# Per-trip guards on the overflow-tile loop of all five engines

A Trainium2 kernel in raw Bass, reviewed for correctness before it was run.

## The reference

~~~python
import numpy as np
import jax
import jax.numpy as jnp
def _softmax(x, axis=-1):
    return jax.nn.softmax(x, axis=axis)
def _gelu(x):
    return jax.nn.gelu(x, approximate=True)
def _silu(x):
    return jax.nn.silu(x)
def _sigmoid(x):
    return jax.nn.sigmoid(x)
def _layernorm(x, axis=-1, eps=1e-05):
    m = jnp.mean(x, axis=axis, keepdims=True)
    v = jnp.var(x, axis=axis, keepdims=True)
    return (x - m) / jnp.sqrt(v + eps)
def _scatter_add(tgt, idx, src, axis=0):
    return tgt.at[idx].add(src)
def _segment_sum(src, seg, n):
    return jax.ops.segment_sum(src, seg, n)
kernel_name = 'mk_xattn_ffn_d1_seqx_r4_12f050'
def setup_inputs(seed: int=0):
    np.random.seed(seed)
    _w = jnp.asarray
    def _rec_inputs():
        import jax
        import jax.numpy as jnp
        _rk = jax.random.key(seed)
        x = 0.000341 + 1 * jax.random.normal(jax.random.fold_in(_rk, 1), (8, 256, 512), jnp.float32)
        _lenS = 256 - jax.random.randint(jax.random.fold_in(_rk, 7), (8,), 0, max(1, 256 // 4) + 1, jnp.int32)
        _lenS2 = 256 - jax.random.randint(jax.random.fold_in(_rk, 8), (8,), 0, max(1, 256 // 4) + 1, jnp.int32)
        _ctx_2048P = jax.random.normal(jax.random.fold_in(_rk, 11), (8, 16, 512), jnp.float32)
        _ctx_2048c = jax.random.dirichlet(jax.random.fold_in(_rk, 511), 0.3 * jnp.ones((16,), jnp.float32), (8, 256))
        _ctx_2048t = jnp.einsum('bsk,bkd->bsd', _ctx_2048c, _ctx_2048P)
        _ctx_2048t = _ctx_2048t * jax.lax.rsqrt(jnp.mean(jnp.square(_ctx_2048t)) + 1e-12) * 0.953939
        ctx_2048 = -1.47943e-05 + 1.00017 * (_ctx_2048t + 0.3 * jax.random.normal(jax.random.fold_in(_rk, 611), (8, 256, 512), jnp.float32))
        return (x, ctx_2048)
    x, ctx_2048 = _rec_inputs()
    def _L0_xattn_setup():
        import jax, jax.numpy as jnp
        import numpy as np
        def _wkv(time_decay, time_first, k, v):
            w = -jnp.exp(time_decay)
            u = time_first
            B, T, C = k.shape
            aa = jnp.zeros((B, C), dtype=k.dtype)
            bb = jnp.zeros((B, C), dtype=k.dtype)
            pp = jnp.full((B, C), -1e+38, dtype=k.dtype)
            def step(carry, kv_t):
                aa, bb, pp = carry
                kt, vt = kv_t
                ww = u + kt
                q = jnp.maximum(pp, ww)
                e1 = jnp.exp(pp - q)
                e2 = jnp.exp(ww - q)
                y_t = (e1 * aa + e2 * vt) / (e1 * bb + e2)
                ww2 = pp + w
                q2 = jnp.maximum(ww2, kt)
                e1b = jnp.exp(ww2 - q2)
                e2b = jnp.exp(kt - q2)
                new_carry = (e1b * aa + e2b * vt, e1b * bb + e2b, q2)
                return (new_carry, y_t)
            ks = jnp.transpose(k, (1, 0, 2))
            vs = jnp.transpose(v, (1, 0, 2))
            _, ys = jax.lax.scan(step, (aa, bb, pp), (ks, vs))
            return jnp.transpose(ys, (1, 0, 2))
        key = jax.random.key(seed)
        k1, k2, k3, k4 = jax.random.split(key, 4)
        B, T, C = (8, 256, 512)
        return {'batch_size': B, 'seq_len': T, 'embedding_dim': C, 'time_decay': jax.random.normal(k1, (C,), dtype=jnp.float32), 'time_first': jax.random.normal(k2, (C,), dtype=jnp.float32), 'k': jax.random.normal(k3, (B, T, C), dtype=jnp.float32), 'v': jax.random.normal(k4, (B, T, C), dtype=jnp.float32)}
    _L0_xattn_all = _L0_xattn_setup()
    _L0_xattn_in = {k: v for k, v in _L0_xattn_all.items() if k in ('time_decay', 'time_first')}
    del _L0_xattn_all
    def _L0_ffn_setup():
        import jax, jax.numpy as jnp
        import numpy as np
        TOP_K = 2
        key = jax.random.key(seed)
        ks = jax.random.split(key, 5)
        B, S, D, M, E = (4, 512, 512, 512, 8)
        x = jax.random.normal(ks[0], (B, S, D), dtype=jnp.float32)
        gate_kernel = jax.random.normal(ks[1], (D, E), dtype=jnp.float32) / np.sqrt(D)
        wi_0 = jax.random.normal(ks[2], (E, D, M), dtype=jnp.float32) / np.sqrt(D)
        wi_1 = jax.random.normal(ks[3], (E, D, M), dtype=jnp.float32) / np.sqrt(D)
        wo = jax.random.normal(ks[4], (E, M, D), dtype=jnp.float32) / np.sqrt(M)
        return {'x': x, 'gate_kernel': gate_kernel, 'wi_0': wi_0, 'wi_1': wi_1, 'wo': wo}
    _L0_ffn_all = _L0_ffn_setup()
    _L0_ffn_in = {k: v for k, v in _L0_ffn_all.items() if k in ('gate_kernel', 'wi_0', 'wi_1', 'wo')}
    del _L0_ffn_all
    return {'x': x, 'ctx_2048': ctx_2048, 'L0_xattn_time_decay': _L0_xattn_in['time_decay'], 'L0_xattn_time_first': _L0_xattn_in['time_first'], 'L0_ffn_gate_kernel': _L0_ffn_in['gate_kernel'], 'L0_ffn_wi_0': _L0_ffn_in['wi_0'], 'L0_ffn_wi_1': _L0_ffn_in['wi_1'], 'L0_ffn_wo': _L0_ffn_in['wo']}
def reference(x, ctx_2048, L0_xattn_time_decay, L0_xattn_time_first, L0_ffn_gate_kernel, L0_ffn_wi_0, L0_ffn_wi_1, L0_ffn_wo):
    import jax
    import jax.numpy as jnp
    def _L0_xattn_ref(batch_size, seq_len, embedding_dim, time_decay, time_first, k, v):
        import jax, jax.numpy as jnp
        import numpy as np
        def _wkv(time_decay, time_first, k, v):
            w = -jnp.exp(time_decay)
            u = time_first
            B, T, C = k.shape
            aa = jnp.zeros((B, C), dtype=k.dtype)
            bb = jnp.zeros((B, C), dtype=k.dtype)
            pp = jnp.full((B, C), -1e+38, dtype=k.dtype)
            def step(carry, kv_t):
                aa, bb, pp = carry
                kt, vt = kv_t
                ww = u + kt
                q = jnp.maximum(pp, ww)
                e1 = jnp.exp(pp - q)
                e2 = jnp.exp(ww - q)
                y_t = (e1 * aa + e2 * vt) / (e1 * bb + e2)
                ww2 = pp + w
                q2 = jnp.maximum(ww2, kt)
                e1b = jnp.exp(ww2 - q2)
                e2b = jnp.exp(kt - q2)
                new_carry = (e1b * aa + e2b * vt, e1b * bb + e2b, q2)
                return (new_carry, y_t)
            ks = jnp.transpose(k, (1, 0, 2))
            vs = jnp.transpose(v, (1, 0, 2))
            _, ys = jax.lax.scan(step, (aa, bb, pp), (ks, vs))
            return jnp.transpose(ys, (1, 0, 2))
        assert seq_len <= 256
        return _wkv(time_decay, time_first, k, v)
    def _L0_ffn_ref(x, gate_kernel, wi_0, wi_1, wo):
        import jax, jax.numpy as jnp
        import numpy as np
        TOP_K = 2
        E = gate_kernel.shape[-1]
        gate_logits = jnp.einsum('bsd,de->bse', x, gate_kernel)
        top_k_weights, top_k_indices = jax.lax.top_k(gate_logits, TOP_K)
        top_k_weights = jax.nn.softmax(top_k_weights.astype(jnp.float32), axis=-1).astype(x.dtype)
        combine_w = jnp.sum(jax.nn.one_hot(top_k_indices, E, dtype=x.dtype) * top_k_weights[..., None], axis=-2)
        h0 = jnp.einsum('bsd,edm->bsem', x, wi_0)
        h1 = jnp.einsum('bsd,edm->bsem', x, wi_1)
        h = jax.nn.silu(h0) * h1 * combine_w[..., None]
        out = jnp.einsum('bsem,emd->bsd', h, wo)
        return out
    x = x + _L0_xattn_ref(8, 256, 512, L0_xattn_time_decay, L0_xattn_time_first, _layernorm(x, axis=-1), ctx_2048)
    x = x + _L0_ffn_ref(_layernorm(x, axis=-1), L0_ffn_gate_kernel, L0_ffn_wi_0, L0_ffn_wi_1, L0_ffn_wo)
    return x
_drawn_inputs = setup_inputs
def setup_inputs(seed=0):
    import zlib
    import numpy as np
    out = dict(_drawn_inputs(seed))
    spreads = {}
    factors = {}
    for name, (base, spread) in spreads.items():
        noise = np.random.default_rng([zlib.crc32(name.encode()), seed]).standard_normal(out[name].shape)
        drawn = base * np.exp(spread * noise) if base else spread * noise
        out[name] = jnp.asarray(drawn.astype(out[name].dtype))
    for name, factor in factors.items():
        out[name] = (out[name] * factor).astype(out[name].dtype)
    return out
~~~

## The kernel before

This version passed the check below.

Parts that the change does not touch are left out, as marked.

~~~python
from contextlib import ExitStack
import concourse.bass as bass
from concourse import mybir
P = 128
B, T, C = 8, 256, 512
NTOK = B * T
NT = NTOK // P
NC = C // P
GT = 4
NG = NT // GT
GW = GT * P
EX, M = 8, 512
NK = C // P
EPS = 1e-5
EXP_LN_SET = 6
CT = 5
CAP = CT * P
FT = CT // 2
PARTS = (slice(0, FT * P), slice(FT * P, CAP))
ENDS = tuple(CAP - P + n for n in (P, P // 2, P // 4, P // 8, 0))
JT = NT
OOB = NTOK
OV = max(n * min(JT - CT, JT) if 2 * n <= 4 else (2 * NTOK + n * (P - 1)) // P - CT * n
# ... lines 24 to 26 left out
ALU, ACT, AX = mybir.AluOpType, mybir.ActivationFunctionType, mybir.AxisListType
def build(nc, x, ctx, decay, first, gate_in, wi0, wi1, wo, out):
# ... lines 29 to 32 left out
    xn_rows = nc.dram_tensor("xn_rows", [NTOK, C], F32, kind="Internal").ap()
    table = nc.dram_tensor("table", [EX * NTOK, 2], I32, kind="Internal").ap()
    with ExitStack() as keep:
        def sb(name, shape, dt=F32, stack=keep):
            return stack.enter_context(nc.sbuf_tensor(name, shape, dt))
        def sem(name):
            return keep.enter_context(nc.semaphore(name))
# ... lines 40 to 65 left out
        X = sa("X", [P, NT, C])
        K = sa("K", [P, GT, C])
        V = sa("V", [P, GT, C])
# ... lines 69 to 76 left out
        Y = sa("Y", [P, NC, GW])
        XN = sa("XN", [P, GT, C])
        KT = sa("KT", [P, 2, GW])
# ... lines 80 to 129 left out
        bank = [keep.enter_context(nc.psum_tensor(f"bank{i}", [P, 512], F32)) for i in range(8)]
# ... lines 131 to 200 left out
        ROUTE_STEPS = 16
        def apart(engine):
            engine.sem_inc(waits_ended, 1)
        block = keep.enter_context(nc.Block())
        @block.sync
        def _(sp):
# ... lines 207 to 216 left out
            for m in range(3):
                sp.dma_start(raw[:, m, :, :], weights[m][0]).then_inc(raw_loaded[m], 16)
            def store(b):
                for j in range(GT):
                    t = b * GT + j
                    sp.wait_ge(x1_made, t + 3)
                    sp.dma_start(out_rows[bass.ds(t * P, P), :], X[:, t, :]).then_inc(x1_stored, 16)
                for j in range(GT):
                    t = b * GT + j
                    sp.wait_ge(xn_made, t + 1)
                    sp.dma_start(xn_rows[bass.ds(t * P, P), :], XN[:, j, :]).then_inc(xn_stored[j], 16)
                for j in range(GT):
                    sp.wait_ge(xn_stored[j], b * 16 + 16)
                sp.sem_inc(xn_free, 1)
            sp.wait_ge(v_turned, NC)
            sp.dma_start(V[:, :, :], v_in[:, GT:2 * GT, :]).then_inc(v_loaded, 16)
            with sp.Fori(1, NG - 1) as s:
                sp.wait_ge(v_turned, (s + 1) * NC)
                sp.dma_start(V[:, :, :], v_in[:, bass.ds((s + 1) * GT, GT), :]).then_inc(v_loaded, 16)
                store(s - 1)
            store(NG - 2)
            store(NG - 1)
            sp.wait_ge(rec_stored, 16 * 2 * GT * (NG + 1))
            sp.wait_ge(x1_stored, 16 * NT)
            sp.sem_inc(phase_a_done, 1)
            sp.dma_start(lists[:, 0:EX * JT, :], table.rearrange("(p n) w -> p n w", p=P)).then_inc(lists_loaded, 16)
            sp.wait_ge(xh_made, FT)
            with sp.Fori(1, EX) as e:
                for m in range(3):
                    sp.wait_ge(wl_made, (e - 1) * 3 * NK + NK * (m + 1))
                    sp.dma_start(raw[:, m, :, :], weights[m][e]).then_inc(raw_loaded[m], 16)
            sp.wait_ge(over_ready, 1)
            sp.wait_ge(fin_made, EX * CT + 2)
            over = sp.value_load(tiles_over[0:1, 0:1], min_val=0, max_val=OV)
            with sp.If(over > 0):
                with sp.Fori(0, OV) as k:
                    sp.wait_ge(o_fin, k + 1)
                    e = sp.value_load(over_expert[0:1, bass.ds(k, 1)], min_val=0, max_val=EX - 1)
                    for m in range(3):
                        sp.dma_start(raw[:, m, :, :], weights[m][e]).then_inc(o_w, 16)
        @block.gpsimd
        def _(pool):
            for s_, n in ((f2_made, 2), (vs_made, 2), (b_scanned, 2), (den_made, 2),
                          (first_made, 2), (y_made, 4), (y_turned, 1), (x1_made, 2), (kt_made, 2), (xn_free, 1),
                          (k_gate_done, 2), (k_gate_read, 1), (ranks_read, 1), (xg_turned, 2),
                          (xl_made, 2), (silu_made, 2),
                          (hm_made, 2), (out_done, 1), (fin_made, 2), (o_fin, 1)):
                pool.sem_inc(s_, n)
            pool.memset(ident[:, :], 0.0).then_inc(ident_made, 1)
            pool.wait_ge(ident_made, 1)
            pool.affine_select(out=ident[:, :], in_=ident[:, :], compare_op=ALU.not_equal, fill=1.0, base=0,
                               pattern=[[-1, P]], channel_multiplier=1).then_inc(ident_made, 1)
            pool.memset(before[:, :], 1.0).then_inc(const_made, 1)
            pool.memset(ones[:, :], 1.0)
            pool.memset(mean_of[:, :], 1.0 / C)
            pool.memset(blank[:, :, 0], OOB).then_inc(blank_made, 1)
            pool.memset(blank[:, :, 1], 0).then_inc(blank_made, 1)
            pool.memset(lists[:, EX * JT, 0:1], OOB)
            pool.memset(lists[:, EX * JT, 1:2], 0)
            pool.memset(rows[0][:, :, :], EX * NTOK).then_inc(row_init, 1)
            pool.memset(recs[0][:, :, :, :], 0).then_inc(row_init, 1)
            pool.iota(cum[:, :], [[NTOK // P, EX]], base=0, channel_multiplier=0,
                      allow_small_or_imprecise_dtypes=True)
            pool.memset(xg[:, :, :], 0.0).then_inc(b_cleared, 1)
# ... lines 281 to 289 left out
            def store_entries(n, last=0):
                row, rec = rows[last], recs[last]
                for i in n:
                    j, c = i // 2, i % 2
                    pool.indirect_dma_start(table, bass.IndirectOffsetOnAxis(ap=row[:, j, c:c + 1], axis=0),
                                            rec[:, j, c, :], None, bounds_check=last_entry,
                                            oob_is_err=False).then_inc(rec_stored, 16)
            last_entry, last_token = pool.to_reg(EX * NTOK - 1), pool.to_reg(NTOK - 1)
            def first_steps(s, c):
# ... lines 299 to 302 left out
            def unit(s, c, between=range(0)):
# ... lines 304 to 307 left out
                pool.wait_ge(y_made, un + 3)
                pool.tensor_tensor(gb, fb, vb, ALU.mult).then_inc(g2_made, 1)
                store_entries(between)
                pool.wait_ge(b_scanned, un + 3)
                fv = fb.rearrange("p (b t) -> p b t", t=T)[:, :, 1:T]
                sv = st_b[:, c % 2, :].rearrange("p (b t) -> p b t", t=T)[:, :, 1:T]
                pool.wait_ge(g2_made, un + 1)
                pool.tensor_tensor(fv, fv, sv, ALU.add).then_inc(den_made, 1)
            def group(s, stores, more):
                if stores:
# ... lines 318 to 345 left out
            def gather_x(p, i):
# ... lines 347 to 352 left out
                pool.indirect_dma_start(xg[:, i % 2, :], None, xn_rows,
                                        bass.IndirectOffsetOnAxis(ap=idx[:, r, j:j + 1], axis=0),
                                        bounds_check=last_token, oob_is_err=False).then_inc(xg_loaded[i % 2], 16)
            def expert(p, r, last):
                e = p * 2 + r
                nxt = [(p, CT + j) if r == 0 else (p + 1, j) for j in range(CT)]
                if not last:
                    gather_x(*nxt[0])
                    gather_x(*nxt[1])
                apart(pool)
                for j in range(CT):
                    pool.indirect_dma_start(acc[:, j, :], None, out_rows,
                                            bass.IndirectOffsetOnAxis(ap=idx[:, r, j:j + 1], axis=0),
                                            bounds_check=last_token, oob_is_err=False).then_inc(acc_loaded[j], 16)
                if not last:
                    gather_x(*nxt[2])
                    gather_x(*nxt[3])
                for j in range(CT):
                    pool.wait_ge(fin_made, e * CT + j + 3)
                    apart(pool)
                    pool.indirect_dma_start(out_rows, bass.IndirectOffsetOnAxis(ap=idx[:, r, j:j + 1], axis=0),
                                            acc[:, j, :], None, bounds_check=last_token,
                                            oob_is_err=False).then_inc(acc_stored[j], 16)
                if not last:
                    gather_x(*nxt[4])
                for j in range(CT):
                    pool.wait_ge(acc_stored[j], (e + 1) * 16)
            for j in range(CT):
                gather_x(0, j)
            with pool.Fori(0, EX // 2 - 1) as p:
                expert(p, 0, False)
                expert(p, 1, False)
            expert(EX // 2 - 1, 0, False)
            expert(EX // 2 - 1, 1, True)
            pool.wait_ge(over_ready, 1)
            pool.wait_ge(fin_made, EX * CT + 2)
            over = pool.value_load(tiles_over[0:1, 0:1], min_val=0, max_val=OV)
            with pool.If(over > 0):
                with pool.Fori(0, OV) as k:
                    pool.wait_ge(o_fin, k + 1)
                    col = pool.value_load(over_column[0:1, bass.ds(k, 1)], min_val=0, max_val=EX * JT)
                    pool.tensor_copy(o_idx[:, :], lists[:, col, :]).then_inc(o_copied, 1)
                    pool.memset(o_x[:, :], 0.0).then_inc(o_copied, 1)
                    pool.memset(o_acc[:, :], 0.0).then_inc(o_copied, 1)
                    pool.wait_ge(o_copied, k * 3 + 3)
                    apart(pool)
                    for dst, src, s_ in ((o_x, xn_rows, o_xin), (o_acc, out_rows, o_ain)):
                        pool.indirect_dma_start(dst[:, :], None, src,
                                                bass.IndirectOffsetOnAxis(ap=o_idx[:, 0:1], axis=0),
                                                bounds_check=last_token, oob_is_err=False).then_inc(s_, 16)
                    pool.wait_ge(o_fin, k + 2)
                    apart(pool)
                    pool.indirect_dma_start(out_rows, bass.IndirectOffsetOnAxis(ap=o_idx[:, 0:1], axis=0),
                                            o_r[:, :], None, bounds_check=last_token,
                                            oob_is_err=False).then_inc(o_sto, 16)
                    pool.wait_ge(o_sto, k * 16 + 16)
        @block.scalar
        def _(act):
            act.add_instruction(mybir.InstLoadActFuncSet(name=nc.get_next_instruction_name(),
                                                         act_func_set_id=EXP_LN_SET))
            act.wait_ge(small_loaded, 48)
            act.activation(etd[:, :], td[:, :], ACT.Exp).then_inc(decay_exp, 1)
            act.wait_ge(decay_exp, 1)
            act.activation(dd[:, :], etd[:, :], ACT.Exp, scale=-1.0).then_inc(decay_exp, 1)
            def first_inv_sqrt(start, log, v, n):
                act.wait_ge(ln1, n * (LN1_STEPS + 2) + 1)
                act.activation(log, v, ACT.Ln).then_inc(ln1_act, 1)
                act.wait_ge(ln1_act, n * 2 + 1)
                act.activation(start, log, ACT.Exp, scale=-0.5).then_inc(ln1_act, 1)
            def exponentials(s, c):
                un = s * NC + c
                act.wait_ge(k_turned, un + 1)
                act.wait_ge(b_scanned, un + 1)
                act.activation(f1[:, c % 2, :], bank[c % 2][:, :], ACT.Exp, bias=ub1[:, c:c + 1])
                act.wait_ge(y_made, un + 1)
                act.activation(f2[:, c, :], bank[c % 2][:, :], ACT.Exp, bias=ub2[:, c:c + 1]).then_inc(f2_made, 1)
                act.wait_ge(v_turned, un + 1)
                act.wait_ge(first_made, un + 1)
                act.activation(vs[:, c % 2, :], bank[2 + c % 2][:, :], ACT.Copy).then_inc(vs_made, 1)
                act.wait_ge(k_gate_done, un + 1)
                act.activation(KT[:, c % 2, :], bank[c % 2][:, :], ACT.Copy).then_inc(kt_made, 1)
            def inverse(s, c):
                un = s * NC + c
# ... lines 436 to 440 left out
            def normalise(g):
                for j in range(GT):
                    t = g * GT + j
                    act.activation(K[:, j, :], X[:, t, :], ACT.Identity, bias=nm1[:, bass.ds(t, 1)],
                                   scale=rs1[:, bass.ds(t, 1)]).then_inc(k_ready, 1)
            def normalised(b):
                act.wait_ge(xn_free, b + 1)
# ... lines 448 to 451 left out
            def ln2_start(b):
# ... lines 453 to 455 left out
                act.activation(q0[:, :], lnv2[:, :], ACT.Exp, scale=-0.5).then_inc(ln2_act, 1)
            def weights(b):
                act.wait_ge(delta_made, b + 1)
                act.activation(e2[:, :], dlt[:, :], ACT.Exp).then_inc(e2_made, 1)
# ... lines 460 to 497 left out
            for n in range(3 * NK):
                if n % NK == 0:
                    act.wait_ge(raw_loaded[n // NK], 16)
                act.activation(wh[0][:, n // NK, n % NK, :], raw[:, n // NK, n % NK, :], ACT.Copy).then_inc(wh_made, 1)
            act.wait_ge(e2_made, NG)
            act.sem_inc(phase_a_done, 1)
            act.wait_ge(phase_a_done, 4)
            def x_high(p, i):
                r, j, tt = i // CT, i % CT, p * 2 * CT + i
                act.wait_ge(xg_turned, tt + 3)
                act.activation(xth[r][:, :, j * P:(j + 1) * P], bank[6 + i % 2].rearrange("p (k n) -> p k n", n=P),
                               ACT.Copy).then_inc(xh_made, 1)
            def w_high(p, r, n):
                e, m = p * 2 + r, n // NK
                if n == 0:
                    act.wait_ge(out_done, e * CT + 1)
                if n % NK == 0:
                    act.wait_ge(raw_loaded[m], (e + 2) * 16)
                act.activation(wh[1 - r][:, m, n % NK, :], raw[:, m, n % NK, :], ACT.Copy).then_inc(wh_made, 1)
            def h_high(p, r, l):
                hb = (p * 2 + r) * 2 * NK + l
                act.wait_ge(hm_made, hb + 3)
                w = PARTS[l // NK]
                act.activation(hth[:, l % NK, w], hm[:, l % 2, 0:w.stop - w.start], ACT.Copy).then_inc(hh_made, 1)
            def silu(p, r, l):
                hb = (p * 2 + r) * 2 * NK + l
                act.wait_ge(h0_done, hb + 1)
                act.wait_ge(hm_made, hb + 1)
                n = PARTS[l // NK].stop - PARTS[l // NK].start
                act.activation(sl[:, l % 2, 0:n], bank[l % 2][:, 0:n], ACT.Silu).then_inc(silu_made, 1)
            def expert(p, r, last):
                nxt = [(p, CT + j) if r == 0 else (p + 1, j) for j in range(CT)]
                for l in range(2 * NK):
                    if l > 0:
                        h_high(p, r, l - 1)
                    if l in (1, 2, 3):
                        x_high(p, r * CT + l + 1)
                    if l in (6, 7) and not last:
                        x_high(*nxt[l - 6])
                    silu(p, r, l)
                    if l >= 2 and not last:
                        w_high(p, r, l - 2)
                h_high(p, r, 2 * NK - 1)
                if not last:
                    for n in range(2 * NK - 2, 3 * NK):
                        w_high(p, r, n)
            for j in range(FT):
                x_high(0, j)
            with act.Fori(0, EX // 2 - 1) as p:
                expert(p, 0, False)
                expert(p, 1, False)
            expert(EX // 2 - 1, 0, False)
            expert(EX // 2 - 1, 1, True)
            act.wait_ge(over_ready, 1)
            act.wait_ge(fin_made, EX * CT + 2)
            over = act.value_load(tiles_over[0:1, 0:1], min_val=0, max_val=OV)
            with act.If(over > 0):
                with act.Fori(0, OV) as k:
                    act.wait_ge(o_xturn, k + 1)
                    act.activation(o_xt[:, :, :], bank[6].rearrange("p (k n) -> p k n", n=P), ACT.Copy).then_inc(o_xtm, 1)
                    act.wait_ge(o_h01, k + 1)
                    act.activation(o_s[:, :], bank[0][:, :], ACT.Silu).then_inc(o_sm, 1)
                    act.wait_ge(o_hturn, k + 1)
                    act.activation(o_ht[:, :, :], bank[7].rearrange("p (k n) -> p k n", n=P), ACT.Copy).then_inc(o_htm, 1)
        @block.vector
        def _(dve):
            def inv_sqrt(v, start, a, b, c, r, sem_, base, n):
                steps = (lambda: dve.tensor_tensor(a, start, start, ALU.mult),
                         lambda: dve.tensor_tensor(b, a, v, ALU.mult),
                         lambda: dve.tensor_scalar(c, b, -0.5, 1.5, ALU.mult, ALU.add),
                         lambda: dve.tensor_tensor(r, c, start, ALU.mult))
                for i in range(len(steps)):
                    steps[i]().then_inc(sem_, 1)
                    dve.wait_ge(sem_, base + i + 1)
            dve.memset(decay_row[:, :, :], 1.0).then_inc(dve_prologue, 1)
            dve.wait_ge(small_loaded, 48)
            dve.tensor_scalar(ub1[:, :], tf[:, :], 0.0, -1.0, ALU.max, ALU.mult)
            dve.tensor_scalar(ub2[:, :], tf[:, :], 0.0, None, ALU.min)
            def ln1_stats(g):
                dve.wait_ge(x_loaded[g], 16)
                for t in range(g * GT, (g + 1) * GT):
                    dve.bn_stats(stat1[:, t, :], X[:, t, :]).then_inc(ln1_stat, 1)
            def ln1_sums(t0, t1, n):
                for t in range(t0, t1):
                    dve.wait_ge(ln1_stat, t + 1)
                    apart(dve)
                    ins = dve.bn_aggr(mv1[:, t, :], stat1[:, t, :])
                ins.then_inc(ln1_sum, 1)
                dve.wait_ge(ln1_sum, n + 1)
                dve.tensor_scalar(ve[:, t0:t1], mv1[:, t0:t1, 1], EPS, None, ALU.add).then_inc(ln1, 1)
            def ln1_finish(t0, t1, n):
                w = slice(t0, t1)
                dve.wait_ge(ln1_act, 2 * n + 2)
                dve.wait_ge(ln1, n * (LN1_STEPS + 2) + 1)
                inv_sqrt(ve[:, w], r0[:, w], na[:, w], nb[:, w], ncf[:, w], rs1[:, w], ln1,
                         n * (LN1_STEPS + 2) + 1, NT)
                dve.tensor_tensor(sd[:, w], ve[:, w], rs1[:, w], ALU.mult)
                dve.scalar_tensor_tensor(nm1[:, w], mv1[:, w, 0], -1.0, rs1[:, w], ALU.mult, ALU.mult).then_inc(ln1, 1)
            ln1_stats(0)
            ln1_sums(0, GT, 0)
# ... lines 598 to 612 left out
            def finish_y(s, c):
# ... lines 614 to 618 left out
                if c == 0:
                    dve.wait_ge(y_turned, s * GT + 1)
                dve.tensor_tensor(yv, nv, rv, ALU.mult).then_inc(y_made, 1)
            def scans(s, c):
                un, q = s * NC + c, c % 2
                dve.wait_ge(f2_made, un + 3)
                dve.wait_ge(vs_made, un + 3)
                dve.tensor_tensor(g1[:, q, :], f1[:, q, :], vs[:, q, :], ALU.mult).then_inc(g1_made, 1)
                dve.wait_ge(den_made, un + 1)
                dve.tensor_tensor_scan(st_b[:, q, 1:GW], decay_row[:, c, 0:GW - 1], f1[:, q, 0:GW - 1], 0.0,
                                       ALU.mult, ALU.add).then_inc(b_scanned, 1)
                dve.wait_ge(g1_made, un + 1)
                dve.tensor_tensor_scan(st_a[:, q, 1:GW], decay_row[:, c, 0:GW - 1], g1[:, q, 0:GW - 1], 0.0,
                                       ALU.mult, ALU.add).then_inc(a_scanned, 1)
            def numerator(s, c):
                un, q = s * NC + c, c % 2
                gv, av = (z.rearrange("p (b t) -> p b t", t=T)[:, :, 1:T] for z in (g2[:, q, :], st_a[:, q, :]))
                dve.wait_ge(g2_made, un + 1)
                dve.wait_ge(a_scanned, un + 1)
                dve.tensor_tensor(gv, gv, av, ALU.add).then_inc(num_made, 1)
            def w_low(h, l, r):
                return dve.tensor_tensor(l, r, h.bitcast(F32), ALU.subtract)
            def scale_k_gate(s):
                dve.wait_ge(k_gate_done, s * NC + NC + 2)
                dve.tensor_tensor(kg[:, :, :], k_gated, sd[:, bass.ds(s * GT, GT)][:, :, None]
                                  .to_broadcast([P, GT, EX]), ALU.mult).then_inc(k_gate_read, 1)
            def done(g, n):
                dve.wait_ge(route, g * ROUTE_STEPS + n)
            def choose(g):
                dve.wait_ge(k_gate_read, g + 2)
                dve.wait_ge(y_gate_done, (g + 1) * NC)
                dve.tensor_tensor(lg[:, :, :], kg[:, :, :], y_gated, ALU.add).then_inc(route, 1)
                done(g, 1)
                apart(dve)
# ... lines 653 to 667 left out
                done(g, 6)
                dve.tensor_tensor(msk[:, :, :], oh[:, :, 0, :], oh[:, :, 1, :], ALU.add).then_inc(mask_made, 1)
                dve.wait_ge(mask_made, g + 1)
                dve.tensor_reduce(cum_add[:, :], msk.rearrange("p j e -> p e j"), AX.X, ALU.add).then_inc(route, 1)
            def find_places(g):
                dve.wait_ge(ranked, g + 1)
                dve.tensor_tensor(ohr[:, :, :, :], oh[:, :, :, :],
                                  ranks[:, :, None, :].to_broadcast([P, GT, 2, EX]),
                                  ALU.mult).then_inc(route, 1)
                done(g, 7)
                dve.tensor_tensor(cum[:, :], cum[:, :], cum_add[:, :], ALU.add).then_inc(ranks_read, 1)
                done(g, 8)
                with nc.allow_low_precision(reason="whole numbers below 2 ** 14"):
                    dve.tensor_reduce(place[:, :, :], ohr[:, :, :, :], AX.X, ALU.add).then_inc(route, 1)
                done(g, 9)
                dve.tensor_scalar(place_p[:, :, :], place[:, :, :], P - 1, (EX * JT).bit_length() - 1,
# ... lines 684 to 686 left out
            def logit_difference(g):
                dve.wait_ge(ln2, g * (LN1_STEPS + 2) + LN1_STEPS + 1)
                done(g, 4)
                dve.tensor_tensor(dlt[:, :], dlt0[:, :], rs2[:, :], ALU.mult).then_inc(delta_made, 1)
            def entries(g, last=0):
                row, rec, recf = rows[last], recs[last], recs[last].bitcast(F32)
# ... lines 693 to 697 left out
                dve.wait_ge(e2_made, g + 1)
                dve.tensor_scalar(e2p[:, :], e2[:, :], 1.0, None, ALU.add).then_inc(route, 1)
                dve.tensor_copy(rec[:, :, :, 0], tok[:, bass.ds(g * GT, GT)][:, :, None]
                                .to_broadcast([P, GT, 2])).then_inc(route, 1)
                done(g, 13)
                dve.reciprocal(recf[:, :, 0, 1], e2p[:, :]).then_inc(route, 1)
                done(g, 15)
                dve.tensor_tensor(recf[:, :, 1, 1], recf[:, :, 0, 1], e2[:, :], ALU.mult).then_inc(route, 1)
                done(g, ROUTE_STEPS)
                dve.sem_inc(rows_made, 1)
            dve.wait_ge(const_made, 2)
            def residual(b, tiles, last=False):
                for j in tiles:
                    t = b * GT + j
                    dve.wait_ge(y_turned, t + 2)
                    dve.tensor_tensor(X[:, t, :], X[:, t, :], bank[j if last else 4 + j % 2][:, :],
                                      ALU.add).then_inc(x1_made, 1)
                    if j % 2:
                        for i in (j - 1, j):
# ... lines 717 to 719 left out
            def ln2_sums(b):
# ... lines 721 to 725 left out
                dve.wait_ge(mv2_made, b + 1)
                dve.tensor_scalar(ve2[:, :], mv2[:, :, 1], EPS, None, ALU.add).then_inc(ln2, 1)
            def ln2_finish(b):
                dve.wait_ge(ln2_act, b * 2 + 2)
                dve.wait_ge(ln2, b * (LN1_STEPS + 2) + 1)
                inv_sqrt(ve2[:, :], q0[:, :], qa[:, :], qb[:, :], qc[:, :], rs2[:, :], ln2,
                         b * (LN1_STEPS + 2) + 1, GT)
                dve.scalar_tensor_tensor(nm2[:, :], mv2[:, :, 0], -1.0, rs2[:, :], ALU.mult, ALU.mult).then_inc(ln2, 1)
            def group(s, back, more):
                b = s - 1
# ... lines 736 to 781 left out
            dve.scalar_tensor_tensor(totals[:, :], iota8[:, :], -float(NTOK), totals_at,
                                     ALU.mult, ALU.add).then_inc(over_made, 1)
            dve.wait_ge(over_made, 1)
            dve.sem_inc(phase_a_done, 1)
            for n in range(3 * NK):
                m, k = n // NK, n % NK
                dve.wait_ge(wh_made, n + 1)
                w_low(wh[0][:, m, k, :], wl[0][:, m, k, :], raw[:, m, k, :]).then_inc(wl_made, 1)
            n = [1]
            def step(ins):
# ... lines 792 to 822 left out
            def wl_chunk(p, r, n):
                e, m = p * 2 + r, n // NK
                dve.wait_ge(wh_made, (e + 1) * 3 * NK + n + 1)
                w_low(wh[1 - r][:, m, n % NK, :], wl[1 - r][:, m, n % NK, :], raw[:, m, n % NK, :]).then_inc(wl_made, 1)
            def h_low(p, r, l):
                hb = (p * 2 + r) * 2 * NK + l
# ... lines 829 to 832 left out
            def gated_product(p, r, l):
# ... lines 834 to 837 left out
                dve.tensor_tensor(hm[:, l % 2, 0:n], bank[2 + l % 2][:, 0:n], sl[:, l % 2, 0:n],
                                  ALU.mult).then_inc(hm_made, 1)
            listf = lists.bitcast(F32)
            def finish(p, r, j):
# ... lines 842 to 844 left out
                dve.wait_ge(acc_loaded[j], (e + 1) * 16)
                dve.scalar_tensor_tensor(acc[:, j, :], bank[4 + (r * CT + j) % 2][:, :],
                                         listf[:, e * JT + j, 1:2], acc[:, j, :],
                                         ALU.mult, ALU.add).then_inc(fin_made, 1)
            def expert(p, r, last):
                nxt = [(p, CT + j) if r == 0 else (p + 1, j) for j in range(CT)]
# ... lines 851 to 854 left out
                        x_low(p, r * CT + l + 1)
                    if l in (6, 7) and not last:
                        x_low(*nxt[l - 6])
                    if l >= 2 and not last:
                        wl_chunk(p, r, l - 2)
                    gated_product(p, r, l)
                h_low(p, r, 2 * NK - 1)
                for j in range(CT):
                    if not last:
                        for n in range(2 * NK - 2, 3 * NK)[j + (j > 0):j + 2]:
                            wl_chunk(p, r, n)
                    finish(p, r, j)
            for j in range(FT):
                x_low(0, j)
            dve.wait_ge(lists_loaded, 16)
            with dve.Fori(0, EX // 2 - 1) as p:
                expert(p, 0, False)
                expert(p, 1, False)
            expert(EX // 2 - 1, 0, False)
            expert(EX // 2 - 1, 1, True)
            dve.wait_ge(fin_made, EX * CT + 2)
            over = dve.value_load(tiles_over[0:1, 0:1], min_val=0, max_val=OV)
            with dve.If(over > 0):
                with dve.Fori(0, OV) as k:
                    dve.wait_ge(o_sm, k + 1)
                    dve.wait_ge(o_h01, k + 1)
                    dve.wait_ge(o_copied, k * 3 + 3)
                    dve.tensor_tensor(o_h[:, :], bank[2][:, :], o_s[:, :], ALU.mult).then_inc(o_hm, 1)
                    dve.wait_ge(o_out, k + 1)
                    dve.wait_ge(o_ain, k * 16 + 16)
                    dve.scalar_tensor_tensor(o_r[:, :], bank[4][:, :], o_idx.bitcast(F32)[:, 1:2], o_acc[:, :],
                                             ALU.mult, ALU.add).then_inc(o_fin, 1)
        @block.tensor
        def _(pe):
            pe.wait_ge(ident_made, 2)
            pe.wait_ge(const_made, 2)
            pe.wait_ge(small_loaded, 48)
            for c in range(NC):
                ins = pe.matmul(gate_mean, mean_of[:, :], gk[:, c, :], start=(c == 0), stop=(c == NC - 1))
            ins.then_inc(gate_summed, 1)
            def turn_kv(s, c):
                un = s * NC + c
                ch = slice(c * P, (c + 1) * P)
                if c == 0:
                    pe.wait_ge(k_ready, s * GT + GT)
                pe.wait_ge(kt_made, un + 1)
                for j in range(GT):
                    ins = pe.transpose(bank[c % 2][:, j * P:(j + 1) * P], K[:, j, ch], ident[:, :])
                ins.then_inc(k_turned, 1)
                if c == 0:
                    pe.wait_ge(v_loaded, s * 16 + 16)
                pe.wait_ge(vs_made, un + 1)
                for j in range(GT):
                    ins = pe.transpose(bank[2 + c % 2][:, j * P:(j + 1) * P], V[:, j, ch], ident[:, :])
                ins.then_inc(v_turned, 1)
            def gate_k(s, c):
# ... lines 911 to 985 left out
            def turn_x(p, i):
# ... lines 987 to 992 left out
                ins.then_inc(xg_turned, 1)
            def split_product(dst, parts):
                terms = [t for lh_, ll_, rh_, rl_ in parts for t in ((lh_, rh_), (lh_, rl_), (ll_, rh_))]
                for i, (a, b_) in enumerate(terms):
# ... lines 997 to 1034 left out
            def expert(p, r, last):
                length = pe.value_load(list_length[0:1, bass.ds(p * 2 + r, 1)], min_val=0, max_val=NTOK)
                for l in range(NK):
                    hidden(p, r, l)
                    if l in (0, 1, 2):
                        turn_x(p, r * CT + l + 2)
                def longer(i):
                    if i == len(ENDS) - 2:
                        rest(p, r, last, ENDS[i], CT)
                    else:
                        with pe.If(length > ENDS[i + 1]):
                            rest(p, r, last, ENDS[i], CT)
                        with pe.Else():
                            longer(i + 1)
                with pe.If(length > ENDS[-1]):
                    longer(0)
                with pe.Else():
                    with pe.If(length > ENDS[-1] - P):
                        rest(p, r, last, ENDS[-1], CT - 1)
                    with pe.Else():
                        rest(p, r, last, ENDS[-1], CT - 2)
            pe.wait_ge(over_ready, 1)
            for j in range(FT):
                turn_x(0, j)
            with pe.Fori(0, EX // 2 - 1) as p:
                expert(p, 0, False)
                expert(p, 1, False)
            expert(EX // 2 - 1, 0, False)
            expert(EX // 2 - 1, 1, True)
            pe.wait_ge(fin_made, EX * CT + 2)
            over = pe.value_load(tiles_over[0:1, 0:1], min_val=0, max_val=OV)
            with pe.If(over > 0):
                with pe.Fori(0, OV) as k:
                    pe.wait_ge(o_xin, k * 16 + 16)
                    for c in range(NK):
                        ins = pe.transpose(bank[6][:, c * P:(c + 1) * P], o_x[:, c * P:(c + 1) * P], ident[:, :])
                    ins.then_inc(o_xturn, 1)
                    pe.wait_ge(o_xtm, k + 1)
                    pe.wait_ge(o_w, k * 48 + 48)
                    for m in range(2):
                        for c in range(NK):
                            ins = pe.matmul(bank[2 * m][:, :], o_xt[:, c, :], raw[:, m, c, :],
                                            start=(c == 0), stop=(c == NK - 1))
                    ins.then_inc(o_h01, 1)
                    pe.wait_ge(o_hm, k + 1)
                    for c in range(NK):
                        ins = pe.transpose(bank[7][:, c * P:(c + 1) * P], o_h[:, c * P:(c + 1) * P], ident[:, :])
                    ins.then_inc(o_hturn, 1)
                    pe.wait_ge(o_htm, k + 1)
                    for c in range(NK):
                        ins = pe.matmul(bank[4][:, :], o_ht[:, c, :], raw[:, 2, c, :],
                                        start=(c == 0), stop=(c == NK - 1))
                    ins.then_inc(o_out, 1)
def kernel(x, ctx_2048, L0_xattn_time_decay, L0_xattn_time_first, L0_ffn_gate_kernel,
           L0_ffn_wi_0, L0_ffn_wi_1, L0_ffn_wo):
    import numpy as np
    import concourse.bacc as bacc
    from concourse.bass_utils import run_bass_kernel_spmd
    nc = bacc.Bacc("TRN2", target_bir_lowering=False, num_devices=1)
    arrays = {
        "in_x": np.ascontiguousarray(x),
        "in_ctx": np.ascontiguousarray(ctx_2048),
        "in_decay": np.ascontiguousarray(np.asarray(L0_xattn_time_decay).reshape(NC, P).T),
        "in_first": np.ascontiguousarray(np.asarray(L0_xattn_time_first).reshape(NC, P).T),
        "in_gate": np.ascontiguousarray(np.asarray(L0_ffn_gate_kernel).reshape(NC, P, EX).transpose(1, 0, 2)),
        "in_wi0": np.ascontiguousarray(L0_ffn_wi_0),
        "in_wi1": np.ascontiguousarray(L0_ffn_wi_1),
        "in_wo": np.ascontiguousarray(L0_ffn_wo),
    }
    args = [nc.dram_tensor(n, a.shape, mybir.dt.from_np(a.dtype), kind="ExternalInput").ap()
            for n, a in arrays.items()]
    out = nc.dram_tensor("out_x", (B, T, C), F32, kind="ExternalOutput").ap()
    build(nc, *args, out)
    r = run_bass_kernel_spmd(nc, [arrays], core_ids=[0])
    return r.results[0]["out_x"]
~~~

## The change

Tokens beyond the fixed capacity of five tiles per expert go through a slow tail loop, which runs a static `OV` trips whenever at least one overflow tile exists. The change wraps each trip's body in `If(over > k)` on sync, gpsimd, scalar, vector and tensor. Only the `over` trips that hold a real tile then load weights, gather rows, multiply and scatter. The remaining trips, which worked on a blank list column, become an empty branch.

~~~diff
--- before.py
+++ after.py
@@ -249,12 +249,13 @@
             sp.wait_ge(fin_made, EX * CT + 2)
             over = sp.value_load(tiles_over[0:1, 0:1], min_val=0, max_val=OV)
             with sp.If(over > 0):
                 with sp.Fori(0, OV) as k:
-                    sp.wait_ge(o_fin, k + 1)
-                    e = sp.value_load(over_expert[0:1, bass.ds(k, 1)], min_val=0, max_val=EX - 1)
-                    for m in range(3):
-                        sp.dma_start(raw[:, m, :, :], weights[m][e]).then_inc(o_w, 16)
+                    with sp.If(over > k):
+                        sp.wait_ge(o_fin, k + 1)
+                        e = sp.value_load(over_expert[0:1, bass.ds(k, 1)], min_val=0, max_val=EX - 1)
+                        for m in range(3):
+                            sp.dma_start(raw[:, m, :, :], weights[m][e]).then_inc(o_w, 16)
         @block.gpsimd
         def _(pool):
             for s_, n in ((f2_made, 2), (vs_made, 2), (b_scanned, 2), (den_made, 2),
                           (first_made, 2), (y_made, 4), (y_turned, 1), (x1_made, 2), (kt_made, 2), (xn_free, 1),
@@ -388,25 +389,26 @@
             pool.wait_ge(fin_made, EX * CT + 2)
             over = pool.value_load(tiles_over[0:1, 0:1], min_val=0, max_val=OV)
             with pool.If(over > 0):
                 with pool.Fori(0, OV) as k:
-                    pool.wait_ge(o_fin, k + 1)
-                    col = pool.value_load(over_column[0:1, bass.ds(k, 1)], min_val=0, max_val=EX * JT)
-                    pool.tensor_copy(o_idx[:, :], lists[:, col, :]).then_inc(o_copied, 1)
-                    pool.memset(o_x[:, :], 0.0).then_inc(o_copied, 1)
-                    pool.memset(o_acc[:, :], 0.0).then_inc(o_copied, 1)
-                    pool.wait_ge(o_copied, k * 3 + 3)
-                    apart(pool)
-                    for dst, src, s_ in ((o_x, xn_rows, o_xin), (o_acc, out_rows, o_ain)):
-                        pool.indirect_dma_start(dst[:, :], None, src,
-                                                bass.IndirectOffsetOnAxis(ap=o_idx[:, 0:1], axis=0),
-                                                bounds_check=last_token, oob_is_err=False).then_inc(s_, 16)
-                    pool.wait_ge(o_fin, k + 2)
-                    apart(pool)
-                    pool.indirect_dma_start(out_rows, bass.IndirectOffsetOnAxis(ap=o_idx[:, 0:1], axis=0),
-                                            o_r[:, :], None, bounds_check=last_token,
-                                            oob_is_err=False).then_inc(o_sto, 16)
-                    pool.wait_ge(o_sto, k * 16 + 16)
+                    with pool.If(over > k):
+                        pool.wait_ge(o_fin, k + 1)
+                        col = pool.value_load(over_column[0:1, bass.ds(k, 1)], min_val=0, max_val=EX * JT)
+                        pool.tensor_copy(o_idx[:, :], lists[:, col, :]).then_inc(o_copied, 1)
+                        pool.memset(o_x[:, :], 0.0).then_inc(o_copied, 1)
+                        pool.memset(o_acc[:, :], 0.0).then_inc(o_copied, 1)
+                        pool.wait_ge(o_copied, k * 3 + 3)
+                        apart(pool)
+                        for dst, src, s_ in ((o_x, xn_rows, o_xin), (o_acc, out_rows, o_ain)):
+                            pool.indirect_dma_start(dst[:, :], None, src,
+                                                    bass.IndirectOffsetOnAxis(ap=o_idx[:, 0:1], axis=0),
+                                                    bounds_check=last_token, oob_is_err=False).then_inc(s_, 16)
+                        pool.wait_ge(o_fin, k + 2)
+                        apart(pool)
+                        pool.indirect_dma_start(out_rows, bass.IndirectOffsetOnAxis(ap=o_idx[:, 0:1], axis=0),
+                                                o_r[:, :], None, bounds_check=last_token,
+                                                oob_is_err=False).then_inc(o_sto, 16)
+                        pool.wait_ge(o_sto, k * 16 + 16)
         @block.scalar
         def _(act):
             act.add_instruction(mybir.InstLoadActFuncSet(name=nc.get_next_instruction_name(),
                                                          act_func_set_id=EXP_LN_SET))
@@ -552,14 +554,15 @@
             act.wait_ge(fin_made, EX * CT + 2)
             over = act.value_load(tiles_over[0:1, 0:1], min_val=0, max_val=OV)
             with act.If(over > 0):
                 with act.Fori(0, OV) as k:
-                    act.wait_ge(o_xturn, k + 1)
-                    act.activation(o_xt[:, :, :], bank[6].rearrange("p (k n) -> p k n", n=P), ACT.Copy).then_inc(o_xtm, 1)
-                    act.wait_ge(o_h01, k + 1)
-                    act.activation(o_s[:, :], bank[0][:, :], ACT.Silu).then_inc(o_sm, 1)
-                    act.wait_ge(o_hturn, k + 1)
-                    act.activation(o_ht[:, :, :], bank[7].rearrange("p (k n) -> p k n", n=P), ACT.Copy).then_inc(o_htm, 1)
+                    with act.If(over > k):
+                        act.wait_ge(o_xturn, k + 1)
+                        act.activation(o_xt[:, :, :], bank[6].rearrange("p (k n) -> p k n", n=P), ACT.Copy).then_inc(o_xtm, 1)
+                        act.wait_ge(o_h01, k + 1)
+                        act.activation(o_s[:, :], bank[0][:, :], ACT.Silu).then_inc(o_sm, 1)
+                        act.wait_ge(o_hturn, k + 1)
+                        act.activation(o_ht[:, :, :], bank[7].rearrange("p (k n) -> p k n", n=P), ACT.Copy).then_inc(o_htm, 1)
         @block.vector
         def _(dve):
             def inv_sqrt(v, start, a, b, c, r, sem_, base, n):
                 steps = (lambda: dve.tensor_tensor(a, start, start, ALU.mult),
@@ -875,16 +878,17 @@
             dve.wait_ge(fin_made, EX * CT + 2)
             over = dve.value_load(tiles_over[0:1, 0:1], min_val=0, max_val=OV)
             with dve.If(over > 0):
                 with dve.Fori(0, OV) as k:
-                    dve.wait_ge(o_sm, k + 1)
-                    dve.wait_ge(o_h01, k + 1)
-                    dve.wait_ge(o_copied, k * 3 + 3)
-                    dve.tensor_tensor(o_h[:, :], bank[2][:, :], o_s[:, :], ALU.mult).then_inc(o_hm, 1)
-                    dve.wait_ge(o_out, k + 1)
-                    dve.wait_ge(o_ain, k * 16 + 16)
-                    dve.scalar_tensor_tensor(o_r[:, :], bank[4][:, :], o_idx.bitcast(F32)[:, 1:2], o_acc[:, :],
-                                             ALU.mult, ALU.add).then_inc(o_fin, 1)
+                    with dve.If(over > k):
+                        dve.wait_ge(o_sm, k + 1)
+                        dve.wait_ge(o_h01, k + 1)
+                        dve.wait_ge(o_copied, k * 3 + 3)
+                        dve.tensor_tensor(o_h[:, :], bank[2][:, :], o_s[:, :], ALU.mult).then_inc(o_hm, 1)
+                        dve.wait_ge(o_out, k + 1)
+                        dve.wait_ge(o_ain, k * 16 + 16)
+                        dve.scalar_tensor_tensor(o_r[:, :], bank[4][:, :], o_idx.bitcast(F32)[:, 1:2], o_acc[:, :],
+                                                 ALU.mult, ALU.add).then_inc(o_fin, 1)
         @block.tensor
         def _(pe):
             pe.wait_ge(ident_made, 2)
             pe.wait_ge(const_made, 2)
@@ -1064,28 +1068,29 @@
             pe.wait_ge(fin_made, EX * CT + 2)
             over = pe.value_load(tiles_over[0:1, 0:1], min_val=0, max_val=OV)
             with pe.If(over > 0):
                 with pe.Fori(0, OV) as k:
-                    pe.wait_ge(o_xin, k * 16 + 16)
-                    for c in range(NK):
-                        ins = pe.transpose(bank[6][:, c * P:(c + 1) * P], o_x[:, c * P:(c + 1) * P], ident[:, :])
-                    ins.then_inc(o_xturn, 1)
-                    pe.wait_ge(o_xtm, k + 1)
-                    pe.wait_ge(o_w, k * 48 + 48)
-                    for m in range(2):
+                    with pe.If(over > k):
+                        pe.wait_ge(o_xin, k * 16 + 16)
                         for c in range(NK):
-                            ins = pe.matmul(bank[2 * m][:, :], o_xt[:, c, :], raw[:, m, c, :],
+                            ins = pe.transpose(bank[6][:, c * P:(c + 1) * P], o_x[:, c * P:(c + 1) * P], ident[:, :])
+                        ins.then_inc(o_xturn, 1)
+                        pe.wait_ge(o_xtm, k + 1)
+                        pe.wait_ge(o_w, k * 48 + 48)
+                        for m in range(2):
+                            for c in range(NK):
+                                ins = pe.matmul(bank[2 * m][:, :], o_xt[:, c, :], raw[:, m, c, :],
+                                                start=(c == 0), stop=(c == NK - 1))
+                        ins.then_inc(o_h01, 1)
+                        pe.wait_ge(o_hm, k + 1)
+                        for c in range(NK):
+                            ins = pe.transpose(bank[7][:, c * P:(c + 1) * P], o_h[:, c * P:(c + 1) * P], ident[:, :])
+                        ins.then_inc(o_hturn, 1)
+                        pe.wait_ge(o_htm, k + 1)
+                        for c in range(NK):
+                            ins = pe.matmul(bank[4][:, :], o_ht[:, c, :], raw[:, 2, c, :],
                                             start=(c == 0), stop=(c == NK - 1))
-                    ins.then_inc(o_h01, 1)
-                    pe.wait_ge(o_hm, k + 1)
-                    for c in range(NK):
-                        ins = pe.transpose(bank[7][:, c * P:(c + 1) * P], o_h[:, c * P:(c + 1) * P], ident[:, :])
-                    ins.then_inc(o_hturn, 1)
-                    pe.wait_ge(o_htm, k + 1)
-                    for c in range(NK):
-                        ins = pe.matmul(bank[4][:, :], o_ht[:, c, :], raw[:, 2, c, :],
-                                        start=(c == 0), stop=(c == NK - 1))
-                    ins.then_inc(o_out, 1)
+                        ins.then_inc(o_out, 1)
 def kernel(x, ctx_2048, L0_xattn_time_decay, L0_xattn_time_first, L0_ffn_gate_kernel,
            L0_ffn_wi_0, L0_ffn_wi_1, L0_ffn_wo):
     import numpy as np
     import concourse.bacc as bacc
~~~

## The check

The check is the build for the chip, then a run in the instruction-level simulator with its race detector on. The run must end, and the outputs must be finite and agree with the reference within bounds. The ways it can end:

A. it passes
B. a data race: two accesses to the same memory (SBUF, PSUM or DRAM) that nothing orders, a PSUM bank conflict among them
C. a semaphore race: a wait that different increments can meet, or an increment or clear that is not ordered with a wait and can change what the wait sees
D. deadlock or hang: instructions wait on each other for ever, whether the build finds the cycle, the simulator stops, or the run times out
E. NaN or inf turns up in an output or on the way
F. wrong values: finite, but they differ from the reference by more than the check allows
G. a read of memory that was never written or still holds another tile's data, or an access out of bounds
H. the build refuses the kernel: no space, an operand or instruction that the hardware rules do not allow, or a check of the builder such as low-precision accumulation
I. the chip stops the program with an error

## The review, before the run

**Do all engines skip the same trips?** This is the main risk: one engine entering a body that another skips would wait for ever. Every engine loads `over` from the same word, `tiles_over[0:1, 0:1]`, with the same bounds. Each has already waited for `fin_made`. Sync, gpsimd, scalar and tensor also wait for `over_ready`. The vector engine has no such wait in the lines shown, and its omitted routing section appears to make the value; that load is unchanged. All five loops are `Fori(0, OV)` with the same test, so each enters exactly trips 0 to `over - 1`.

**Counts of increments against waits.** The skipped trips are the last ones, so the entered trips form an unbroken prefix and the `k`-based thresholds stay right.
- `o_fin` starts at 1 from gpsimd's opening list and gains 1 per entered trip. Sync and gpsimd wait for `k + 1` at the top, and gpsimd waits for `k + 2` before its scatter.
- `o_copied` gains 3 per trip against `k * 3 + 3`.
- `o_w` gains 3 × 16 = 48 against `k * 48 + 48`.
- `o_xin`, `o_ain` and `o_sto` gain 16 each against `k * 16 + 16`.
- `o_xturn`, `o_xtm`, `o_h01`, `o_sm`, `o_hm`, `o_hturn`, `o_htm` and `o_out` gain 1 each against `k + 1`.

With `over = 2`, for example, `o_fin` ends at 3 and `o_w` at 96. No later line waits for a total based on `OV`, and the loop is the last code in every engine's block.

**Reuse of buffers.** Inside an entered trip the order of waits, instructions and increments is the old one.
- `raw` is overwritten only after `o_fin >= k + 1`, which follows the previous trip's last matmul through `o_out`.
- `o_idx`, `o_x` and `o_acc` are rewritten after the same wait. Gpsimd has also waited for `o_sto`, so the previous scatter has finished reading `o_r` and `o_idx`.
- `o_r` is rewritten only after `o_ain` for trip `k`, which gpsimd issues after the previous `o_sto`.
- Two tiles may name the same token under different experts. The `o_sto` wait orders the first write of `out_rows` before the next gather.

**PSUM.** Banks 0, 2, 4, 6 and 7 have the same writers and readers. The chain `o_xturn`, `o_xtm`, `o_h01`, `o_sm`, `o_hm`, `o_hturn`, `o_htm`, `o_out` still separates the engines. Each product still begins with `start=(c == 0)`.

**Is a real tile skipped?** The routing code that fills `over_column` is not shown. With `CT = 5`, `JT = 16` and two choices per token, the `OV` formula gives 22 for two fully loaded experts (2 × 11). A table of all possible overflow slots would need 8 × 11 = 88, so 22 entries imply a list compacted from index 0. The bound `max_val=OV` on `tiles_over` fits a count of those entries. The bound `EX * JT` on the column is the blank column, filled with `OOB`. Trips at or beyond `over` therefore gathered and scattered nothing, and dropping them changes no output.

**Uninitialised reads and numerics.** `o_x` and `o_acc` are still cleared in each entered trip before the bounds-checked gathers. The arithmetic and dtypes are unchanged.

**Build.** The test compares two runtime values, where the older tests compare one with a constant. `k` already serves as an expression in wait values and slices, and `over` comes from `value_load` on the same engine. Nested `If` blocks inside `Fori` already exist in the tensor engine's `expert`. Keeping `over` live through the loop costs one register per engine. Silu and Copy on the scalar engine already ran inside a conditional loop.

**Least trust.** The register-against-register form `If(over > k)` deserves the least trust, because no other line shown uses it. The hidden meaning of `tiles_over` comes next: a value that is not a compact count would drop contributions.

A 89%, B 1%, C 2%, D 2%, E 0%, F 2%, G 0%, H 4%, I 0%.

Forecast: A.

## The result

The version passed the check.

## Which parts matter

Each of these was run through the same check:

- the change without its part at lines 392 to 408 (from `pool.wait_ge(o_fin, k + 1)`) of the kernel before: passed the check
- the change without its part at lines 879 to 886 (from `dve.wait_ge(o_sm, k + 1)`) of the kernel before: passed the check
- the change without its part at lines 1068 to 1087 (from `pe.wait_ge(o_xin, k * 16 + 16)`) of the kernel before: passed the check

## Why

**What the three part-removal runs say.** They limit what the check exercised. `o_fin` starts at 1 from gpsimd's opening list and gains 1 per guarded vector trip, so it ends at `1 + over`. Suppose 0 < `over` < `OV`.

- Without its guard, gpsimd enters trip `k = over`. Its first wait, `pool.wait_ge(o_fin, k + 1)`, is met by `1 + over`. It then reaches `pool.wait_ge(o_fin, k + 2)`, which needs `over + 2`. The only later increment is the vector engine's `.then_inc(o_fin, 1)` in that trip, and the vector engine skips it.
- Without its guard, the vector engine stops at `dve.wait_ge(o_sm, k + 1)` in trip `over`. Scalar has raised `o_sm` only `over` times and skips that trip.
- Without its guard, tensor stops at `pe.wait_ge(o_xin, k * 16 + 16)`. Gpsimd has raised `o_xin` to `16 * over` and skips the trip that would add the rest.

Each of these would never end, and the check requires the run to end. All three passed. So on the check's inputs `over` was either 0, with the outer `If(over > 0)` not taken, or exactly `OV`, with every inner test true.

The printed numbers favour 0. Two choices for each of 2,048 tokens over 8 experts average 512 rows, and `CAP` is 640. Filling 22 trips would need nearly every token to choose the same two experts. The value itself was not printed, so this is an inference.

**Why the change holds for other values of `over`, by the code (not run).** All five engines load `over` from `tiles_over[0:1, 0:1]` after `wait_ge(fin_made, EX * CT + 2)`. All five test `over > k` over the same `Fori(0, OV)`. The entered trips are therefore the same prefix, 0 to `over - 1`, on every engine.

Thresholds written in `k` need an unbroken prefix, and the guard leaves one. `o_copied` gains 3 against `k * 3 + 3`, `o_w` gains 48 against `k * 48 + 48`, and `o_sto` gains 16 against `k * 16 + 16`. Nothing after the loop waits for a total based on `OV`.

Reuse of the buffers across trips keeps its old order. Sync overwrites `raw` after `o_fin` reaches `k + 1`, which follows the previous `o_out` through the vector engine. Gpsimd rewrites `o_idx` after `pool.wait_ge(o_sto, k * 16 + 16)` of the previous trip.

**What would have broken it.** Leaving the guard off gpsimd, vector or tensor hangs when 0 < `over` < `OV`, as counted above, though those three versions passed here. An unguarded sync stops one trip later, at `sp.wait_ge(o_fin, k + 1)` of trip `over + 1`, so with `over = OV - 1` it would not hang (not run). A test of `over > k + 1` on all five engines would drop the last real tile without a hang (not run).

**The build.** The comparison of two runtime values in `If(over > k)` was accepted on all five engines. If `over` was 0, no run took the inner branch.

**Not settled.** The runs do not tell `over = 0` from `over = OV`. They do not show the inner test turning false after being true. The lines that fill `tiles_over` and `over_column` are left out, so the claim that real tiles fill entries 0 to `over - 1` rests on the bounds and on the blank column, not on a run. Versions without the sync or the scalar guard were not run.

## On a chip

The pass leaves open whether the overflow loop ends and computes correctly on a chip when some but not all of its trips are real; this rests on the code and on the three part-removal runs, none of which can have met such a value. The Trainium skill's page "Debugging Trainium Hangs" names unsatisfiable semaphore waits as one cause of a hang, which is what a guard missing on gpsimd, vector or tensor would produce there.

## The review in hindsight

The forecast was right. Its main argument was that every engine loads `over` from the same word and applies the same test, so that "the entered trips form an unbroken prefix and the `k`-based thresholds stay right". The doubt over the register-against-register `If` was fair; the build accepted the form, but if `over` was 0 no run evaluated it.

One real gap remains. The review called an engine entering a body that another skips "the main risk" and worked an example with `over = 2`, but never asked what `over` is on the check's inputs. An average of 512 rows per expert against `CAP` 640 suggests zero. The three versions with one guard missing passed, so on these inputs that risk could not show. The review's proof about partial trips is sound reading, but the pass does not confirm it.

## What to carry to other kernels

When a static loop gains a runtime guard on several engines, check that every engine tests the same value, that the entered trips are an unbroken prefix, and that nothing later waits for the full count. Then estimate whether the test data makes the guard both true and false. Here three versions with one guard missing passed, so a pass alone says little about a guarded slow path; an input with 0 < `over` < `OV` is needed to test it.
